# A change to a kernel

A Trainium2 kernel in raw Bass. Each change is traced through the code before it is run; then its result is given, and at the end why.

## The inputs

From the reference program:

~~~python
kernel_name = 'mk_early_fusion_embed_d1_tok_img768_r4_867a82'
~~~

The reference program's inputs, by name, type and shape:

~~~text
x: float32 [32, 3, 96, 96]
x_txt: int32 [32, 128]
L0_tok_stem_w: float32 [96, 3, 4, 4]
L0_tok_stem_b: float32 [96]
L0_tok_bn1_g: float32 [96]
L0_tok_bn1_b: float32 [96]
L0_tok_bn1_m: float32 [96]
L0_tok_bn1_v: float32 [96]
L0_tok_off_w: float32 [32, 96, 4, 4]
L0_tok_off_b: float32 [32]
L0_tok_dcn_w: float32 [192, 96, 4, 4]
L0_tok_dcn_b: float32 [192]
L0_tok_bn2_g: float32 [192]
L0_tok_bn2_b: float32 [192]
L0_tok_bn2_m: float32 [192]
L0_tok_bn2_v: float32 [192]
L0_txt_weight: float32 [50257, 192]
L0_attn_Wq: float32 [192, 192]
L0_attn_bq: float32 [192]
L0_attn_Wk: float32 [192, 192]
L0_attn_bk: float32 [192]
L0_attn_Wv: float32 [192, 192]
L0_attn_bv: float32 [192]
L0_attn_Wo: float32 [192, 192]
L0_attn_bo: float32 [192]
L0_ffn_w1: float32 [512, 192, 16]
L0_ffn_w2: float32 [192, 512, 16]
~~~

## The kernel

This version passes the check below. Parts that the changes do not touch are left out, as marked.

~~~python
from contextlib import ExitStack
import concourse.bass as bass
from concourse import mybir
ALU = mybir.AluOpType
ACT = mybir.ActivationFunctionType
F32 = mybir.dt.float32
F32R = mybir.dt.float32r
BF16 = mybir.dt.bfloat16
I32 = mybir.dt.int32
AX_X = mybir.AxisListType.X
P = 128
B = 32
D = 192
# ... lines 14 to 20 left out
VIS = HO * HO
TXT = 128
TOK = VIS + TXT
ROWS = TOK // 2
PAIRS = B // 2
# ... lines 26 to 30 left out
PIXC = ROWC * HS
# ... lines 32 to 37 left out
HID = 512
# ... lines 39 to 49 left out
    def __init__(self, engine, sem, base=0):
        self.engine, self.sem, self.base, self.n = engine, sem, base, 0
# ... lines 52 to 64 left out
    def sem(name):
        return stack.enter_context(nc.semaphore(name))
# ... lines 67 to 74 left out
def fold_norm(nc, dve, s, pow_done, rows, std, inv, half):
    bias, gamma, beta, mean, var = (rows[:, j, :] for j in range(5))
    s.run(nc.vector.tensor_scalar(std[:, :], var, EPS, None, ALU.add))
    dve.wait_ge(pow_done, 1)
    s.run(nc.vector.tensor_tensor(half[:, :], inv[:, :], inv[:, :], ALU.mult))
    s.run(nc.vector.tensor_tensor(half[:, :], half[:, :], std[:, :], ALU.mult))
    s.run(nc.vector.tensor_scalar(half[:, :], half[:, :], -0.5, 1.5, ALU.mult, ALU.add))
    s.run(nc.vector.tensor_tensor(inv[:, :], inv[:, :], half[:, :], ALU.mult))
    s.run(nc.vector.tensor_tensor(inv[:, :], inv[:, :], gamma, ALU.mult))
    s.run(nc.vector.tensor_tensor(std[:, :], bias, mean, ALU.subtract))
    s.run(nc.vector.tensor_tensor(std[:, :], std[:, :], inv[:, :], ALU.mult))
    s.run(nc.vector.tensor_tensor(std[:, :], std[:, :], beta, ALU.add))
    return std[:, :]
def stem_phase(nc, patches, stem_w, cvec, hT_all, pix_scr, txt_idx, table, txt_scr):
    with ExitStack() as stack:
        sb, ps, sem = memories(nc, stack)
# ... lines 91 to 171 left out
        def _(dve):
# ... lines 173 to 175 left out
            nc.vector.tensor_tensor(w[0:PATCH, :], w[0:PATCH, :], inv[0:PATCH, :], ALU.mult).then_inc(w_ready, 1)
            nc.vector.tensor_copy(w[KPAD:KPAD + 1, :], shift[KPAD:KPAD + 1, :]).then_inc(w_ready, 1)
            def image(t, u, first):
# ... lines 179 to 188 left out
                s.run(nc.vector.tensor_scalar(q_scale[:, u:u + 1], q_amax[:, u:u + 1], 1e-8, 1.0 / QMAX,
                                              ALU.max, ALU.mult))
# ... lines 191 to 193 left out
                s.run(nc.vector.tensor_scalar(q[:, :], e[:, :], q_rec[:, u:u + 1], MAGIC, ALU.mult, ALU.add))
                s.run(nc.vector.tensor_scalar(q[:, :], q[:, :], MAGIC, -QMAX, ALU.subtract, ALU.max))
                s.run(nc.vector.tensor_scalar(q[:, :], q[:, :], QMAX, q_scale[:, u:u + 1], ALU.min, ALU.mult))
                s.run(nc.vector.tensor_tensor(q[:, :], q[:, :], e[:, :], ALU.subtract))
                nc.vector.tensor_tensor(q[:, :], e[:, :], q[:, :], ALU.add).then_inc(q_done, 1)
# ... lines 199 to 204 left out
        def _(pe):
            pe.wait_ge(w_ready, 2)
            pe.wait_ge(ones_set, 2)
            def image(t, u, first):
# ... lines 209 to 215 left out
                for c in range(NPIXC):
                    last = nc.tensor.matmul(pix[0:PIXC, u, c * C1:(c + 1) * C1],
                                            x[0:KPAD + 1, c * PIXC:(c + 1) * PIXC], w[0:KPAD + 1, :],
                                            start=True, stop=True)
                last.then_inc(stem_done, 1)
# ... lines 221 to 226 left out
        def _(act):
            def image(t, u, first):
# ... lines 229 to 232 left out
                nc.scalar.activation(y, chan[0:C1, u % 2, :, 0:PIX // 2], ACT.Copy, scale=SLOPE).then_inc(scaled, 1)
                nc.scalar.activation(by_pixel[u][0:PIXC, :], pix[0:PIXC, u % 2, 0:NPIXC * C1], ACT.Copy,
# ... lines 235 to 240 left out
def offset_phase(nc, off_w, off_vec, grid, hT_all, pos_scr):
    GI = 8
    NG = B // GI
    C2 = 2 * TAPS
    with ExitStack() as stack:
        sb, ps, sem = memories(nc, stack)
# ... lines 247 to 267 left out
        def _(pe):
            pe.wait_ge(weights_in, 48)
            taps = hT_all[0:C1, :].rearrange("p (b i r j s) -> p r s b i j", b=B, i=HO, r=K, j=HO, s=K)
            for kk in range(TAPS):
                for g in range(NG):
                    last = nc.tensor.matmul(acc[g * C2:(g + 1) * C2, 0:GI * VIS], w[0:C1, kk, :],
                                            taps[:, kk // K, kk % K, g * GI:(g + 1) * GI],
                                            start=(kk == 0), stop=(kk == TAPS - 1))
            last.then_inc(conv_done, 1)
        @block.vector
        def _(dve):
            dve.wait_ge(weights_in, 48)
            dve.wait_ge(conv_done, 1)
            nc.vector.scalar_tensor_tensor(pos[:, :], acc[:, 0:GI * VIS], bias[:, 0:1], base[:, :],
                                           ALU.add, ALU.add).then_inc(pos_ready, 1)
def sample_phase(nc, pos_scr, pix_neg, pix_scr, samp_all):
    S2 = SAMPLES // 2
    with ExitStack() as stack:
        sb, ps, sem = memories(nc, stack)
# ... lines 287 to 326 left out
        def _(dve):
            def weigh(t, u, first):
# ... lines 329 to 334 left out
                nc.vector.tensor_tensor(wt[0:PIXC, u], dy[u][0:PIXC],
                                        hx[u][0:PIXC, :].rearrange("p (a n) -> p a n", a=1)
                                        .to_broadcast([PIXC, NPIXC, SAMPLES]), ALU.mult).then_inc(weights, 1)
# ... lines 338 to 343 left out
        def _(act):
# ... lines 345 to 355 left out
            def store(t, u):
                act.wait_ge(product, 2 * t + u + 1)
                nc.scalar.activation(
                    samp_all[0:C1, :, bass.ds((2 * t + u) * VIS, VIS)],
                    acc[0:C1, u, :, 0:S2].rearrange("p h (k n) -> p h k n", n=VIS), ACT.Copy).then_inc(stored, 1)
# ... lines 361 to 369 left out
        def _(pe):
            def image(t, u, first):
# ... lines 372 to 375 left out
                for half in range(2):
                    for c in range(NPIXC):
                        rows = PIXC if c < NPIXC - 1 else LASTPIX
                        last = nc.tensor.matmul(acc[0:C1, u, half, 0:S2], h[u][0:rows, c * C1:(c + 1) * C1],
                                                wt[0:rows, u, c, half * S2:(half + 1) * S2],
                                                start=(c == 0), stop=(c == NPIXC - 1))
                last.then_inc(product, 1)
# ... lines 383 to 387 left out
def deform_phase(nc, dcn_w, vec, samp_all, vis_scr):
    with ExitStack() as stack:
        sb, ps, sem = memories(nc, stack)
# ... lines 391 to 421 left out
        def _(pe):
            pe.wait_ge(vectors_in, 32)
            for t in range(VT):
                if t >= 4:
                    pe.wait_ge(step, 3 * (t - 4) + 1)
                for kk in range(TAPS):
                    last = nc.tensor.matmul(acc[:, t % 4, 0:D], samp_all[0:C1, kk, t * P:(t + 1) * P],
                                            w[0:C1, kk, :], start=(kk == 0), stop=(kk == TAPS - 1))
                last.then_inc(product, 1)
        @block.vector
        def _(dve):
# ... lines 433 to 436 left out
            for t in range(VT):
                dve.wait_ge(product, t + 1)
                y = tok[:, t, :]
                s.run(nc.vector.tensor_tensor(y, acc[:, t % 4, 0:D], inv[:, :], ALU.mult))
                s.run(nc.vector.tensor_tensor(y, y, shift, ALU.add))
                s.run(nc.vector.scalar_tensor_tensor(y, y, SLOPE, y, ALU.mult, ALU.max))
                dve.sem_inc(tok_ready, 1)
def layer_stats(nc, dve, s, held, x, stats, mv, ve):
# ... lines 445 to 448 left out
    for n in range(4):
        last = s.mark(nc.vector.bn_aggr(mv[0:ROWS, n, :], stats[0:ROWS, n, :]))
    s.after(last)
    s.mark(nc.vector.tensor_scalar(ve[0:ROWS, :], mv[0:ROWS, :, 1], EPS, None, ALU.add))
def layer_rest(nc, dve, s, pow_done, pow_count, x, xn, mv, ve, rstd, tmp):
    s.n = LN_VAR
    dve.wait_ge(pow_done, pow_count)
    s.run(nc.vector.tensor_tensor(tmp[0:ROWS, :], rstd[0:ROWS, :], rstd[0:ROWS, :], ALU.mult))
    s.run(nc.vector.tensor_tensor(tmp[0:ROWS, :], tmp[0:ROWS, :], ve[0:ROWS, :], ALU.mult))
    s.run(nc.vector.tensor_scalar(tmp[0:ROWS, :], tmp[0:ROWS, :], -0.5, 1.5, ALU.mult, ALU.add))
    s.run(nc.vector.tensor_tensor(rstd[0:ROWS, :], rstd[0:ROWS, :], tmp[0:ROWS, :], ALU.mult))
    for n in range(4):
        last = nc.vector.tensor_scalar(xn[0:ROWS, n, 0:D], x[0:ROWS, n, :], mv[0:ROWS, n, 0:1],
                                       rstd[0:ROWS, n:n + 1], ALU.subtract, ALU.mult)
        if n < 3:
            s.mark(last)
    return last
LN_VAR = 9
LN_STEPS = 16
def attend_phase(nc, a, vis_scr, txt_scr, h_scr, w_raw, w1_in):
# ... lines 469 to 471 left out
    with ExitStack() as stack:
        sb, ps, sem = memories(nc, stack)
# ... lines 474 to 570 left out
        def _(pool):
# ... lines 572 to 582 left out
            def pair(tt, u):
# ... lines 584 to 588 left out
                pool.tensor_tensor(resid[u][0:ROWS], x[u][0:ROWS],
                                   bo[0:ROWS, :, :].to_broadcast([ROWS, 4, D]), ALU.add).then_inc(resid_ready, 1)
# ... lines 591 to 596 left out
        def _(dve):
# ... lines 598 to 621 left out
            def low(at, count, dst, high, factor):
                bank, c = at
                cols = dst.shape[-1]
                dve.wait_ge(split, count)
                nc.vector.scalar_tensor_tensor(dst, high.bitcast(F32), factor, xb[:, bank, 0:cols], ALU.mult,
                                               ALU.add).then_inc(emptied[bank], 1)
            def low_q(u, g, at, count):
                low(at, count, q1[u][:, g, :], qh[:, g, :], minus_low[:, 0:1])
            def low_k(u, g, at, count):
                low(at, count, k2[u][:, g, :], k1[u][:, g, :], -1.0)
            def low_max(at, count):
                low(at, count, mT[:], mh[:], minus_low[:, 1:2])
# ... lines 634 to 639 left out
            def invert(g, at):
                bank, c = at
                dve.wait_ge(emptied[bank], c + 1)
                cols = slice(g * TOK, (g + 1) * TOK)
                nc.vector.reciprocal(rec[:, cols], total[:, cols]).then_inc(inverted, 1)
            def weigh(a, at):
# ... lines 646 to 648 left out
                nc.vector.tensor_tensor(oT[:], xb[:, bank, 0:SC].rearrange("p (g n) -> p g n", n=TOK),
                                        rec[:].rearrange("p (g n) -> p g n", n=TOK), ALU.mult).then_inc(emptied[bank], 1)
            def residual(u, i, at):
                bank, c = at
                dve.wait_ge(filled[bank], c + 1)
                nc.vector.tensor_tensor(h2[u][0:ROWS, 2 * i:2 * i + 2, :],
                                        xb[0:ROWS, bank, 0:2 * D].rearrange("p (n d) -> p n d", n=2),
                                        resid[u][0:ROWS, 2 * i:2 * i + 2, :], ALU.add).then_inc(emptied[bank], 1)
# ... lines 657 to 721 left out
        def _(act):
            act.wait_ge(const_in, CONSTS)
            def turned(i, at):
# ... lines 725 to 727 left out
                nc.scalar.activation(xT[0:rows, i, :], xb[0:rows, bank, 0:PT], ACT.Copy).then_inc(emptied[bank], 1)
            def high(dst, at):
                bank, c = at
                act.wait_ge(filled[bank], c + 1)
                nc.scalar.activation(dst, xb[:, bank, 0:dst.shape[-1]], ACT.Copy).then_inc(split, 1)
            def sums(at):
                bank, c = at
                act.wait_ge(filled[bank], c + 1)
                nc.scalar.activation(total[:], xb[:, bank, 0:SC], ACT.Copy).then_inc(emptied[bank], 1)
# ... lines 737 to 741 left out
            def pair(tt, u, more=True):
                t = 2 * tt + u
                v = 1 - u
                for i in range(2):
                    for q in range(4):
                        expo(2 * t + i, q)
                        if i == 0 and more:
# ... lines 749 to 751 left out
                            if q == 2:
                                for g in range(2):
                                    high(qh[:, g, :], use(t, Q[g]))
                    if i == 0 and more:
                        high(qh[:, 2, :], use(t, Q[2]))
                    sums(use(t, SUM[i]))
                    if i == 0 or more:
                        high(mh[:], use(t, MAX[i]))
                    if i == 0 and more:
                        for g in range(HG):
                            high(k1[v][:, g, :], use(t, K_[g]))
            for i in range(2):
                turned(i, start(START["X"][i]))
            for g in range(HG):
                high(qh[:, g, :], start(START["Q"][g]))
            for g in range(HG):
                high(k1[0][:, g, :], start(START["K"][g]))
            high(mh[:], start(START["MAX"]))
# ... lines 770 to 777 left out
        def _(pe):
# ... lines 779 to 789 left out
            def turn_x(t, i, at):
# ... lines 791 to 795 left out
                for n in range(4):
                    last = nc.tensor.transpose(xb[0:rows, bank, n * ROWS:(n + 1) * ROWS],
                                               xn[0:ROWS, n, d:d + rows], ident[0:ROWS, 0:ROWS])
                last.then_inc(filled[bank], 1)
# ... lines 800 to 804 left out
            def values(i, at):
                bank = claim(at)
                for n in range(2):
                    cols = slice((2 * i + n) * ROWS, (2 * i + n + 1) * ROWS)
                    y = xb[0:ROWS, bank, n * D:(n + 1) * D]
                    nc.tensor.matmul(y, xT[0:D0, 0, cols], wv[0:D0, 0, :], start=True, stop=False)
                    last = nc.tensor.matmul(y, xT[0:D1 + 1, 1, cols], wv[0:D1 + 1, 1, :], start=False, stop=True)
                last.then_inc(filled[bank], 1)
            def queries_scores(a, u, i, q, first=False):
# ... lines 814 to 819 left out
                for g in range(HG):
                    for k in (k1[u], k2[u]):
                        for j in range(2):
                            r = slice(64 * h + 32 * j, 64 * h + 32 * j + 32)
                            last = nc.tensor.matmul(sc[0:ROWS, j, g * TOK:(g + 1) * TOK],
# ... lines 825 to 827 left out
                last.then_inc(by_query, 1)
            def keys_scores(a, u, i, q, first=False):
# ... lines 830 to 835 left out
                for g in range(HG):
                    for k in (k1[u], k2[u], None):
                        for j in range(2):
# ... lines 839 to 842 left out
                            last = nc.tensor.matmul(tp[0:ROWS, 2 * h + j, g * TOK:(g + 1) * TOK], left, right,
                                                    start=False, stop=(g == HG - 1 and k is None))
                last.then_inc(by_key, 1)
            def turn_max(a, at):
                bank = claim(at)
                pe.wait_ge(doubled, a + 1)
                for n in range(2):
                    last = nc.tensor.transpose(xb[:, bank, n * ROWS:(n + 1) * ROWS],
                                               mx[0:ROWS, n, :, :].rearrange("p j g -> p (j g)"),
                                               ident[0:ROWS, 0:ROWS])
                last.then_inc(filled[bank], 1)
            def mix(u, i, at, sums):
                bank = claim(at)
                for g in range(HG):
                    for c in range(2):
                        for j in range(4):
                            left = ones[0:ROWS, :] if sums else va[u][0:ROWS, 2 * i + c, 4 * g + j, :]
                            last = nc.tensor.matmul(xb[32 * j:32 * j + 32, bank, g * TOK:(g + 1) * TOK], left,
                                                    prT[0:ROWS, c, HG * j + g, :], start=(c == 0), stop=(c == 1))
                last.then_inc(filled[bank], 1)
            def project_out(at, mixed):
                bank = claim(at)
                read(mixed)
                for n in range(2):
                    for g in range(HG):
                        last = nc.tensor.matmul(xb[0:ROWS, bank, n * D:(n + 1) * D], oT[:, g, n * ROWS:(n + 1) * ROWS],
                                                wo[:, g, :], start=(g == 0), stop=(g == HG - 1))
                last.then_inc(filled[bank], 1)
# ... lines 871 to 884 left out
                            queries_scores(a + 1, w, 1 - i, q)
                        if i == 0 and more and q == 0:
                            for j in range(2):
                                turn_x(t + 1, j, use(t, X[j]))
                        if q == 1:
                            if i == 1:
                                project_out(use(t, Y[1]), use(t, MIX[0]))
                            elif not first:
                                project_out(use(t, Y[0]), use(t - 1, MIX[1]))
                        if q == 2 and more:
                            if i == 0:
                                read(use(t, X[0]), use(t, X[1]))
                                for g in range(2):
                                    project(wq, g, use(t, Q[g]))
                            else:
                                values(0, use(t, V[0]))
                    if i == 0 and more:
                        project(wq, 2, use(t, Q[2]))
                    pe.wait_ge(exped, 4 * a + 4)
                    mix(u, i, use(t, SUM[i]), True)
                    if nxt:
                        turn_max(a + 1, use(t, MAX[i]))
                    if more:
                        if i == 0:
                            for g in range(HG):
                                project(wk, g, use(t, K_[g]))
                        else:
                            values(1, use(t, V[1]))
                    if i == 0:
                        read(*(start(START["V"][j]) if first else use(t - 1, V[j]) for j in range(2)))
                    mix(u, i, use(t, MIX[i]), False)
            for j in range(2):
                turn_x(0, j, start(START["X"][j]))
            read(*(start(START["X"][j]) for j in range(2)))
            for g in range(HG):
                project(wq, g, start(START["Q"][g]))
            for g in range(HG):
                project(wk, g, start(START["K"][g]))
            for i in range(2):
                values(i, start(START["V"][i]))
            read(start(START["K"][1]), start(START["K"][2]))
            for q in range(4):
                queries_scores(0, 0, 0, q, True)
            turn_max(0, start(START["MAX"]))
            pair(0, 0, first=True)
            pair(0, 1)
            with pe.Fori(1, PAIRS // 2 - 1) as tt:
                for u in range(2):
                    pair(tt, u)
            pair(PAIRS // 2 - 1, 0)
            pair(PAIRS // 2 - 1, 1, more=False)
            project_out(use(PAIRS, Y[0]), use(PAIRS - 1, MIX[1]))
def spline_phase(nc, a, h_scr, hid_scr, out, w_raw, w1_in):
    S1 = 6
    W2X = 2 * D0
    MC = HID // P
    HALVES = 8
    RING = 4
    HALF = S1 // 2
    HC = HALF * PT
    C1_ = S1 * PT
    CH = HID // P
    C2_ = 4 * HID
    SPLIT = HID
    L1F, L1U = 2 * HALVES, HALVES
    with ExitStack() as stack:
        sb, ps, sem = memories(nc, stack)
        layer1_low = [("spline1_weights_low", [P, HALVES, HALF * HID], F32R)]
# ... lines 953 to 962 stand in the diff
                      [(f"spline2_f_high{i}", [P, SPLIT], F32R) if n == 0 else
                       (f"spline2_f{i}", [P, C2_ - SPLIT], F32) for i in range(RING) for n in range(2)])
        f_high, f_rest = f2[0::2], f2[1::2]
        n_, t_, a_, b_ = ([sb(f"spline_{k}{u}", [P, C2_]) for u in range(2)] for k in ("n", "t", "a", "b"))
        bias1 = sb("spline1_offset", [P, S1])
        bias2 = sb("spline2_offset", [P, 4])
        fold = sb("spline_fold", [P, 3])
        ident = sb("spline1_identity", [P, P])
        minus_half = sb("spline1_half", [P, 4])
        x = sb("spline1_x", [P, 4, D])
        xn = sb("spline1_xn", [P, 4, W2X])
        stats, mv = sb("spline1_stats", [P, 4, 6]), sb("spline1_mv", [P, 4, 2])
        ve, rstd, tmp = (sb(f"spline1_{k}", [P, 4]) for k in ("ve", "rstd", "tmp"))
        hid = [sb(f"spline1_hid{m}", [P, PT]) for m in range(MC)]
# ... lines 977 to 983 stand in the diff
        y = [x[:, 2 + u, :] for u in range(2)]
        dve_held, pool_held = sem("spline1_dve_held"), sem("spline1_pool_held")
        const_in, half_set, fold_set = sem("spline_const_in"), sem("spline1_half_set"), sem("spline_fold_set")
        w_high_ready, w_low_ready = sem("spline1_w_high"), sem("spline1_w_low")
        w2_in = [sem(f"spline2_w_in{i}") for i in range(4)]
        w2_high_ready, w2_ready = sem("spline2_w_high"), sem("spline2_w_ready")
        x_in = sem("spline1_x_in")
        ln, pow_done, xn_ready, twice = (sem(f"spline1_{k}") for k in ("ln", "pow", "xn_ready", "twice"))
        xT_ready = sem("spline1_xT_ready")
        s_ready, n_ready, fold_ready, t_ready = (sem(f"spline_{k}") for k in ("s_ready", "n_ready", "fold_ready", "t_ready"))
        a2_ready, b_ready, b2_ready = (sem(f"spline_{k}") for k in ("a2_ready", "b_ready", "b2_ready"))
        outer_ready, inner_ready, v_ready = (sem(f"spline_{k}") for k in ("outer", "inner", "v_ready"))
        high_ready, low_ready = sem("spline_high_ready"), sem("spline_low_ready")
        f_ready, f_used = sem("spline_f_ready"), sem("spline_f_used")
        summed, emptied = sem("spline1_summed"), sem("spline1_emptied")
# ... lines 999 to 1005 stand in the diff
        def _(sp):
            sp.dma_start(ident[:], a["identity"]).then_inc(const_in, 16)
            sp.dma_start(bias1[:], a["spline1_bias"]).then_inc(const_in, 16)
            sp.dma_start(bias2[:], a["spline2_bias"]).then_inc(const_in, 16)
            def load(t):
                sp.dma_start(x[0:ROWS], h_scr[bass.ds(t * PT, PT), :].rearrange("(n p) d -> p n d", p=ROWS)
                             ).then_inc(x_in, 16)
            def reload(t):
                sp.wait_ge(xn_ready, t)
                load(t)
            def leave(t):
                for m in range(MC):
                    sp.wait_ge(emptied, MC * t + m + 1)
                    sp.dma_start(hid_scr[:, m, bass.ds(t * PT, PT)], hid[m][:]).then_inc(hid_out[m], 16)
            def load_x(q, u):
                sp.dma_start(x2[u], hid_scr[:, :, bass.ds(q * P, P)]).then_inc(x2_in[u], 16)
            def load_h(q, u):
                sp.dma_start(h[u], h_scr[bass.ds(q * P, P), :]).then_inc(h_in[u], 16)
            load(0)
            reload(1)
            reload(2)
            with sp.Fori(0, PAIRS - 3) as t:
                reload(t + 3)
                leave(t)
            leave(PAIRS - 3)
            sp.wait_ge(xT_ready, PAIRS)
            sp.wait_ge(twice, PAIRS)
            for m in range(MC):
                sp.wait_ge(hid_out[m], 16)
            for u in range(2):
                load_x(u, u)
            sp.wait_ge(xn_ready, PAIRS)
            for u in range(2):
                load_h(u, u)
            leave(PAIRS - 2)
            for i in range(4):
                sp.wait_ge(f_used, HALVES * (PAIRS - 1) + 2 * i + 2)
                sp.dma_start(w2[:, i], a["w2"][:, i]).then_inc(w2_in[i], 16)
            def move_x(q, u):
                sp.wait_ge(s_ready, S1 * PAIRS + 4 * q + 4)
                load_x(q + 2, u)
            def move_h(q, u, more=True):
                sp.wait_ge(y_ready, q + 1)
                sp.dma_start(out[bass.ds(q * P, P), :], y[u]).then_inc(y_out[u], 16)
                if more:
                    load_h(q + 2, u)
            for m in range(MC):
                sp.wait_ge(hid_out[m], 16 * (PAIRS - 1))
            move_x(0, 0)
            leave(PAIRS - 1)
            move_x(1, 1)
            for m in range(MC):
                sp.wait_ge(hid_out[m], 16 * PAIRS)
            with sp.Fori(1, OT // 2 - 1) as tt:
                for u in range(2):
                    move_x(2 * tt + u, u)
                    move_h(2 * tt + u - 2, u)
            move_x(OT - 3, 0)
            move_h(OT - 5, 0)
            move_h(OT - 4, 1)
            move_h(OT - 3, 0)
            move_h(OT - 2, 1, False)
            move_h(OT - 1, 0, False)
            sp.wait_ge(y_out[0], 16 * (OT // 2 + 1))
            sp.wait_ge(y_out[1], 16 * (OT // 2))
        @block.gpsimd
        def _(pool):
            pool.memset(minus_half[:, :], -0.5).then_inc(half_set, 1)
# ... lines 1074 to 1089 left out
        def _(dve):
            def norm_in(t):
                dve.wait_ge(x_in, 16 * t + 16)
                layer_stats(nc, dve, Step(dve, ln, LN_STEPS * t), dve_held, x, stats, mv, ve)
            def norm_out(t, first=False):
                if not first:
                    dve.wait_ge(xT_ready, t)
                layer_rest(nc, dve, Step(dve, ln, LN_STEPS * t), pow_done, t + 1, x, xn, mv, ve, rstd,
                           tmp).then_inc(xn_ready, 1)
            def weight_low(j):
                dve.wait_ge(w_high_ready, j + 1)
                nc.vector.tensor_tensor(w_low[:, j, :], w_raw[:, j, :], w_high[:, j, :].bitcast(F32),
                                        ALU.subtract).then_inc(w_low_ready, 1)
            def outer(g, u, cols):
                dve.wait_ge(a2_ready, g + 1)
                nc.vector.scalar_tensor_tensor(a_[u][:, 0:cols], t_[u][:, 0:cols], 2.0, a_[u][:, 0:cols],
                                               ALU.subtract, ALU.mult).then_inc(outer_ready, 1)
            def inner(g, u, cols):
                dve.wait_ge(b2_ready, g + 1)
                nc.vector.scalar_tensor_tensor(b_[u][:, 0:cols], t_[u][:, 0:cols], 1.0, b_[u][:, 0:cols],
                                               ALU.subtract, ALU.mult).then_inc(inner_ready, 1)
            def value(g, u, cols):
                dve.wait_ge(outer_ready, g + 1)
                dve.wait_ge(inner_ready, g + 1)
                nc.vector.tensor_tensor(b_[u][:, 0:cols], b_[u][:, 0:cols], a_[u][:, 0:cols],
                                        ALU.subtract).then_inc(v_ready, 1)
            def low1(k, u):
                dve.wait_ge(high_ready, k + 1)
                nc.vector.tensor_tensor(t_[u][:, 0:C1_].bitcast(F32R), b_[u][:, 0:C1_], a_[u][:, 0:C1_],
                                        ALU.subtract).then_inc(low_ready, 1)
            def low2(q, u):
                dve.wait_ge(high_ready, PAIRS + q + 1)
                nc.vector.tensor_tensor(v_low[u][:], b_[u][:, 0:SPLIT], v_high[u][:].bitcast(F32),
                                        ALU.subtract).then_inc(low_ready, 1)
            def take1(k, u, j, first):
                i, half = divmod(j, 2)
                cols = slice(half * HC, (half + 1) * HC)
                if j == 0:
                    dve.wait_ge(low_ready, k + 1)
                if not (first and j < RING):
                    dve.wait_ge(f_used, HALVES * k + j - RING + 1)
                for part, v in enumerate((a_[u], t_[u])):
                    nc.vector.scalar_tensor_tensor(f[j % RING][:, part * HC:(part + 1) * HC], n_[u][:, cols], MAGIC + i,
                                                   v[:, cols], ALU.is_equal, ALU.mult).then_inc(f_ready, 1)
            def take2(q, u, i):
                if i == 0:
                    dve.wait_ge(low_ready, PAIRS + q + 1)
                dve.wait_ge(f_used, L1U * PAIRS + 4 * q + i - RING + 1)
                for dst, n, v in ((f_high[i], n_[u][:, 0:SPLIT], v_high[u][:].bitcast(F32)),
                                  (f_low[i], n_[u][:, 0:SPLIT], v_low[u][:].bitcast(F32)),
                                  (f_rest[i], n_[u][:, SPLIT:C2_], b_[u][:, SPLIT:C2_])):
                    nc.vector.scalar_tensor_tensor(dst[:], n, MAGIC + i, v, ALU.is_equal, ALU.mult).then_inc(f_ready, 1)
            def tile1(tt, u, first=False, more=True, more2=True):
                k, v = 2 * tt + u, 1 - u
                for j in range(HALVES):
                    take1(k, u, j, first)
                    if first and j < 4:
                        weight_low(j + 4)
                    if more2 and j == 4:
                        norm_in(k + 2)
                    if j == 5:
                        if more2:
                            norm_out(k + 2)
                        outer(k + 1, v, C1_ if more else C2_)
                    if j == 6:
                        inner(k + 1, v, C1_ if more else C2_)
                        value(k + 1, v, C1_ if more else C2_)
                if more:
                    low1(k + 1, v)
                else:
# ... lines 1160 to 1166 stand in the diff
                take2(q, u, 0)
                if more:
                    outer(PAIRS + q + 1, v, C2_)
                take2(q, u, 1)
                if more:
                    inner(PAIRS + q + 1, v, C2_)
                take2(q, u, 2)
                if more:
                    value(PAIRS + q + 1, v, C2_)
                if first:
                    dve.wait_ge(f_used, W2_LOW_FREE)
                    weight2_low(0)
                take2(q, u, 3)
                if first:
                    for i in range(1, 4):
                        weight2_low(i)
                if more:
                    low2(q + 1, v)
                if not first:
                    leave(tt - 1 if u == 0 else tt, q - 1, v, early)
            def leave(tt, q, u, early):
                dve.wait_ge(f_used, L1U * PAIRS + 4 * q + 4)
# ... lines 1189 to 1194 stand in the diff
            norm_out(0, True)
            weight_low(0)
            norm_in(1)
            norm_out(1)
            for j in range(1, 4):
                weight_low(j)
            outer(0, 0, C1_)
            inner(0, 0, C1_)
            value(0, 0, C1_)
            low1(0, 0)
            tile1(0, 0, True)
            tile1(0, 1)
            with dve.Fori(1, PAIRS // 2 - 1) as tt:
                for u in range(2):
                    tile1(tt, u)
            tile1(PAIRS // 2 - 1, 0, more2=False)
            tile1(PAIRS // 2 - 1, 1, more=False, more2=False)
            tile2(0, 0, True)
            tile2(0, 1, early=True)
            tile2(1, 0, early=True)
            tile2(1, 1)
            with dve.Fori(2, OT // 2) as tt:
                for u in range(2):
                    tile2(tt, u)
            tile2(OT // 2, 0, more=False)
            leave(OT // 2, OT - 1, 0, False)
        @block.scalar
        def _(act):
            act.wait_ge(const_in, 48)
            act.wait_ge(fold_set, 3)
            def weight_high(j):
                act.wait_ge(w1_in, 16)
                nc.scalar.activation(w_high[:, j, :], w_raw[:, j, :], ACT.Copy).then_inc(w_high_ready, 1)
            def folds(g, src, t, cols):
                nc.scalar.activation(t[:, 0:cols], src[:, 0:cols], ACT.Abs, bias=fold[:, 0:1],
                                     scale=4.0).then_inc(fold_ready, 1)
                act.wait_ge(fold_ready, 2 * g + 1)
                nc.scalar.activation(t[:, 0:cols], t[:, 0:cols], ACT.Abs, bias=fold[:, 1:2]).then_inc(fold_ready, 1)
                act.wait_ge(fold_ready, 2 * g + 2)
                nc.scalar.activation(t[:, 0:cols], t[:, 0:cols], ACT.Abs, bias=fold[:, 2:3]).then_inc(t_ready, 1)
            def square_outer(g, u, cols):
                act.wait_ge(t_ready, g + 1)
                nc.scalar.activation(a_[u][:, 0:cols], t_[u][:, 0:cols], ACT.Square, bias=2.0,
                                     scale=-1.0).then_inc(a2_ready, 1)
            def square_inner(g, u, cols):
                nc.scalar.activation(b_[u][:, 0:cols], t_[u][:, 0:cols], ACT.Relu, bias=1.0,
                                     scale=-1.0).then_inc(b_ready, 1)
                act.wait_ge(b_ready, g + 1)
                nc.scalar.activation(b_[u][:, 0:cols], b_[u][:, 0:cols], ACT.Square, scale=2.0).then_inc(b2_ready, 1)
            def round_in(u, src, cols):
                nc.scalar.activation(n_[u][:, 0:cols], src[:, 0:cols], ACT.Copy, bias=MAGIC).then_inc(n_ready, 1)
            def basis1(k, u, first=False):
                act.wait_ge(xT_ready, k + 1)
                if not first:
                    act.wait_ge(f_ready, L1F * (k - 1))
                for r in range(S1):
                    nc.scalar.activation(t_[u][:, r * PT:(r + 1) * PT], xT[:, r // 4, 0:PT], ACT.Identity,
                                         bias=bias1[:, r:r + 1], scale=SPL_SCALE).then_inc(s_ready, 1)
                act.wait_ge(s_ready, S1 * (k + 1))
                round_in(u, t_[u], C1_)
                folds(k, t_[u], t_[u], C1_)
                square_outer(k, u, C1_)
                square_inner(k, u, C1_)
            def high1(k, u):
                act.wait_ge(v_ready, k + 1)
                nc.scalar.activation(a_[u][:, 0:C1_].bitcast(F32R), b_[u][:, 0:C1_], ACT.Copy).then_inc(high_ready, 1)
            def position(tt, q, u, dst):
                act.wait_ge(x2_in[u], 16 * tt + 16)
                for r in range(4):
                    nc.scalar.activation(dst[:, r * HID:(r + 1) * HID].rearrange("p (c n) -> p c n", c=CH), x2[u],
                                         ACT.Identity, bias=bias2[:, r:r + 1], scale=SPL_SCALE).then_inc(s_ready, 1)
                act.wait_ge(s_ready, S1 * PAIRS + 4 * q + 4)
            def before2(tt, q, u):
                act.wait_ge(n_ready, PAIRS + q)
                position(tt, q, u, s_)
                act.wait_ge(v_ready, PAIRS + q - 1)
                folds(PAIRS + q, s_, t_[u], C2_)
                square_outer(PAIRS + q, u, C2_)
            def after2(q, u):
                act.wait_ge(f_ready, L1F * PAIRS + 12 * (q - 1))
                round_in(u, s_, C2_)
                square_inner(PAIRS + q, u, C2_)
            def high2(q, u):
                act.wait_ge(v_ready, PAIRS + q + 1)
# ... lines 1279 to 1285 stand in the diff
                        act.wait_ge(summed, (MC - 1) * t + m + 1)
                    else:
                        act.wait_ge(f_used, HALVES * t + HALVES)
                    if not first:
                        act.wait_ge(hid_out[m], 16 * t)
                    nc.scalar.activation(hid[m][:], acc[:, m, 0:PT], ACT.Copy, scale=1.0 / 6.0).then_inc(emptied, 1)
            for j in range(4):
                weight_high(j)
            basis1(0, 0, True)
            for j in range(4, 6):
                weight_high(j)
            high1(0, 0)
            for j in range(6, 8):
                weight_high(j)
            basis1(1, 1, True)
            high1(1, 1)
            def tile1(tt, u, first=False):
                k = 2 * tt + u
                empty(k - 2, first)
                basis1(k, u)
                high1(k, u)
            tile1(1, 0, True)
            tile1(1, 1)
            with act.Fori(2, PAIRS // 2) as tt:
                for u in range(2):
                    tile1(tt, u)
            empty(PAIRS - 2)
            act.wait_ge(f_ready, L1F * (PAIRS - 1))
            position(0, 0, 0, t_[0])
            round_in(0, t_[0], C2_)
            folds(PAIRS, t_[0], t_[0], C2_)
            square_outer(PAIRS, 0, C2_)
            square_inner(PAIRS, 0, C2_)
            act.wait_ge(f_used, S_FREE)
# ... lines 1320 to 1326 stand in the diff
            weight2_high(2)
            before2(1, 2, 0)
            empty(PAIRS - 1)
            weight2_high(3)
            high2(1, 1)
            def tile2(tt, u):
                q = 2 * tt + u
                after2(q, u)
                before2(tt + 1 if u else tt, q + 1, 1 - u)
                high2(q, u)
            tile2(1, 0)
            with act.Fori(1, OT // 2 - 1) as tt:
                tile2(tt, 1)
                tile2(tt + 1, 0)
            tile2(OT // 2 - 1, 1)
            after2(OT - 1, 0)
            high2(OT - 1, 0)
        @block.tensor
        def _(pe):
            def turn(t, first=False):
                pe.wait_ge(xn_ready, t + 1)
                pe.wait_ge(twice, t + 1)
                if not first:
                    pe.wait_ge(s_ready, S1 * t)
                for i in range(2):
                    for n in range(4):
                        last = nc.tensor.transpose(xT[:, i, n * ROWS:(n + 1) * ROWS],
                                                   xn[0:ROWS, n, i * D0:(i + 1) * D0], ident[0:ROWS, 0:ROWS])
                last.then_inc(xT_ready, 1)
            def layer1(k, first=False, more=True):
                for j in range(HALVES):
                    if first:
                        pe.wait_ge(w_low_ready, j + 1)
                    pe.wait_ge(f_ready, L1F * k + 2 * j + 2)
                    for m in range(MC):
                        if j == 0 and not first:
                            pe.wait_ge(emptied, MC * (k - 1) + m + 1)
                        for r in range(HALF):
                            start, stop = j == 0 and r == 0, j == HALVES - 1 and r == HALF - 1
                            at = r * HID + m * P
                            high, low = w_high[:, j, at:at + P], w_low[:, j, at:at + P]
                            x_high, x_low = (f[j % RING][:, part * HC + r * PT:part * HC + (r + 1) * PT]
                                              for part in range(2))
                            z = acc[:, m, 0:PT]
                            nc.tensor.matmul(z, high, x_high, start=start, stop=False)
                            nc.tensor.matmul(z, high, x_low, start=False, stop=False)
                            last = nc.tensor.matmul(z, low, x_high, start=False, stop=stop)
                        if j == HALVES - 1 and m < MC - 1:
                            last.then_inc(summed, 1)
                    last.then_inc(f_used, 1)
                    if j == 4 and more:
                        turn(k + 2)
            def layer2(q, u, first=False):
                z = acc2[:, u, 0:D]
                for i in range(4):
                    if first and u == 0:
                        pe.wait_ge(w2_in[i], 16)
                        pe.wait_ge(w2_ready, i + 1)
                    pe.wait_ge(f_ready, L1F * PAIRS + 12 * q + 3 * i + 3)
                    if i == 0 and not first:
                        pe.wait_ge(y_ready, q - 1)
                    for r in range(4 * CH):
# ... lines 1389 to 1397 stand in the diff
                                                    start=False, stop=stop)
                    last.then_inc(f_used, 1)
            pe.wait_ge(const_in, 48)
            turn(0, True)
            turn(1)
            layer1(0, True)
            with pe.Fori(1, PAIRS - 2) as k:
                layer1(k)
            layer1(PAIRS - 2, more=False)
            layer1(PAIRS - 1, more=False)
            for u in range(2):
                layer2(u, u, True)
            with pe.Fori(1, OT // 2) as tt:
                for u in range(2):
                    layer2(2 * tt + u, u)
            layer2(OT - 1, 0)
def program(nc, a, out):
    def scratch(name, *shape):
        return nc.dram_tensor(name, shape, F32, kind="Internal").ap()
    txt_scr = scratch("txt_scr", B * TXT, D)
    pos_scr = scratch("pos_scr", B, 2 * SAMPLES)
    pix_scr = scratch("pix_scr", B, PIXC, NPIXC * C1)
    vis_scr = scratch("vis_scr", B * VIS, D)
    h_scr = scratch("h_scr", ALL, D)
    tokens(nc, a, txt_scr, pos_scr, pix_scr, vis_scr)
    hid_scr = scratch("hid_scr", P, HID // P, ALL)
    with ExitStack() as stack:
        sb, ps, sem = memories(nc, stack)
        w1_in = sem("spline1_w_in")
        with nc.sbuf_tensor("spline1_weights_raw", [P, 8, 3 * HID], F32) as w_raw:
            attend_phase(nc, a, vis_scr, txt_scr, h_scr, w_raw, w1_in)
        spline_phase(nc, a, h_scr, hid_scr, out.rearrange("b n d -> (b n) d"), w_raw, w1_in)
def tokens(nc, a, txt_scr, pos_scr, pix_scr, vis_scr):
    with ExitStack() as stack:
        hT_all = memories(nc, stack)[0]("stem_by_channel", [P, B * PIX])
        stem_phase(nc, a["patches"], a["stem_w"], a["stem_vec"], hT_all, pix_scr,
                   a["txt_idx"], a["table"], txt_scr)
        offset_phase(nc, a["off_w"], a["off_bias"], a["off_grid"], hT_all, pos_scr)
    with ExitStack() as stack:
        samp_all = memories(nc, stack)[0]("samples", [P, TAPS, B * VIS])
        sample_phase(nc, pos_scr, a["pix_neg"], pix_scr, samp_all)
        deform_phase(nc, a["dcn_w"], a["dcn_vec"], samp_all, vis_scr)
def layouts(i):
    import numpy as np
    f32 = np.float32
    def rep(*v):
        v = np.stack([np.asarray(x) for x in v])
        return np.broadcast_to(v[None], (P,) + v.shape)
    x = np.asarray(i["x"])
    tap = np.arange(TAPS)
    at = np.arange(HO) * K
    grid = np.zeros((TAPS, 2, HO, HO), f32)
    grid[:, 0] = at[None, :, None] + (tap // K)[:, None, None]
    grid[:, 1] = at[None, None, :] + (tap % K)[:, None, None]
    p = np.arange(PIXC)
    def chunks(w):
        r = np.zeros((P, 2) + w.shape[1:], w.dtype)
        r[:, 0], r[0:D1, 1] = w[0:D0], w[D0:D]
        return r
    def heads(w):
        w = w.reshape(w.shape[:-1] + (HG, 4, DH))
        return np.concatenate([w, w], -1).reshape(w.shape[:-3] + (HG, P))
    def biased(w, b):
        r = chunks(w)
        r[D1, 1] = b
        return r
    w = {k: np.asarray(v) for k, v in i.items() if k.startswith("L0_attn")}
    dist = np.abs(np.arange(P)[:, None, None] + ROWS * np.arange(2)[:, None] - np.arange(TOK))
# ... lines 1466 to 1475 left out
    return {
        "w1": w1t,
        "w2": w2t,
# ... lines 1479 to 1512 left out
~~~

## The check

Each version is built for the chip and then run in the instruction-level simulator with its race detector on. The run must end, and the outputs must be finite and agree with the reference within bounds. A version can fail by a data race, a semaphore race, a deadlock, NaN or inf, wrong values, a read of memory that it has not written, or a refusal by the build. The simulator fills memory that was never written with NaN and refuses most reads of bytes that still belong to an earlier tile.

## Change 1, to the kernel above

~~~diff
--- before.py
+++ after.py
@@ -953,10 +953,10 @@
         layer2_spare = ([(f"spline2_f_low{i}", [P, SPLIT], F32R) for i in range(RING)] +
                         [(f"spline2_v_{k}{u}", [P, SPLIT], F32R) for k in ("high", "low") for u in range(2)] +
                         [("spline2_s", [P, C2_], F32)] +
-                        [(f"spline2_weights_{k}", [P, 4, CH, D], F32R) for k in ("high", "low")])
+                        [("spline2_weights_split", [P, 4, CH, 2, D], F32R)])
         (w_low,), spare = share(nc, stack, layer1_low, layer2_spare)
         f_low, v_high, v_low, s_ = spare[0:4], spare[4:6], spare[6:8], spare[8]
-        w2_high, w2_low = spare[9:11]
+        w2_split = spare[9]
         (w2,), (w_high,) = share(nc, stack, [("spline2_weights", [P, 4, 4 * CH, D], F32)],
                                  [("spline1_weights_high", [P, HALVES, HALF * HID], F32R)])
         f, f2 = share(nc, stack, [(f"spline1_f{i}", [P, C2_], F32R) for i in range(RING)],
@@ -977,7 +977,7 @@
         acc = ps("spline1_acc", [P, MC, 512])
         xT = ps("spline1_xT", [P, 2, 512])
         acc2 = ps("spline2_acc", [P, 2, 512])
-        S_FREE, W2_FREE, W2_LOW_FREE = (HALVES * (PAIRS - 1) + j for j in (4, 6, 8))
+        S_FREE, W2_LOW_FREE = HALVES * (PAIRS - 1) + 4, HALVES * PAIRS
         x2 = [xn[:].rearrange("p n d -> p (n d)")[:, u * HID:(u + 1) * HID].rearrange("p (c n) -> p c n", c=CH)
               for u in range(2)]
         h = [x[:, u, :] for u in range(2)]
@@ -999,7 +999,7 @@
         hid_out = [sem(f"spline1_hid_out{m}") for m in range(MC)]
         x2_in = [sem(f"spline2_x_in{u}") for u in range(2)]
         h_in = [sem(f"spline2_h_in{u}") for u in range(2)]
-        y_ready = sem("spline2_y_ready")
+        h_added, y_ready = sem("spline2_h_added"), sem("spline2_y_ready")
         y_out = [sem(f"spline2_y_out{u}") for u in range(2)]
         block = stack.enter_context(nc.Block())
         @block.sync
@@ -1160,7 +1160,7 @@
                     low2(0, 0)
             def weight2_low(i):
                 dve.wait_ge(w2_high_ready, i + 1)
-                nc.vector.tensor_tensor(w2_low[:, i], w2[:, i, 0:CH, :], w2_high[:, i].bitcast(F32),
+                nc.vector.tensor_tensor(w2_split[:, i, :, 1, :], w2[:, i, 0:CH, :], w2_split[:, i, :, 0, :].bitcast(F32),
                                         ALU.subtract).then_inc(w2_ready, 1)
             def tile2(tt, u, first=False, more=True, early=False):
                 q, v = 2 * tt + u, 1 - u
@@ -1189,6 +1189,9 @@
                 dve.wait_ge(h_in[u], 16 * tt + 16)
                 if not early:
                     dve.wait_ge(y_out[u], 16 * tt)
+                nc.vector.scalar_tensor_tensor(h[u], acc2[:, u, D:2 * D], 1.0 / 6.0, h[u], ALU.mult,
+                                               ALU.add).then_inc(h_added, 1)
+                dve.wait_ge(h_added, q + 1)
                 nc.vector.scalar_tensor_tensor(y[u], acc2[:, u, 0:D], 1.0 / 6.0, h[u], ALU.mult,
                                                ALU.add).then_inc(y_ready, 1)
             norm_in(0)
@@ -1279,7 +1282,8 @@
                 nc.scalar.activation(v_high[u][:], b_[u][:, 0:SPLIT], ACT.Copy).then_inc(high_ready, 1)
             def weight2_high(i):
                 act.wait_ge(w2_in[i], 16)
-                nc.scalar.activation(w2_high[:, i], w2[:, i, 0:CH, :], ACT.Copy).then_inc(w2_high_ready, 1)
+                act.wait_ge(f_used, HALVES * (PAIRS - 1) + 5 + i)
+                nc.scalar.activation(w2_split[:, i, :, 0, :], w2[:, i, 0:CH, :], ACT.Copy).then_inc(w2_high_ready, 1)
             def empty(t, first=False):
                 for m in range(MC):
                     if m < MC - 1:
@@ -1320,7 +1324,6 @@
             high2(0, 0)
             act.wait_ge(f_ready, L1F * PAIRS)
             before2(0, 1, 1)
-            act.wait_ge(f_used, W2_FREE)
             weight2_high(0)
             weight2_high(1)
             after2(1, 1)
@@ -1389,9 +1392,10 @@
                         cols = slice(r * P, (r + 1) * P)
                         start, stop = i == 0 and r == 0, i == 3 and r == 4 * CH - 1
                         if r < CH:
-                            nc.tensor.matmul(z, f_high[i][:, cols], w2_high[:, i, r, :], start=start, stop=False)
-                            nc.tensor.matmul(z, f_high[i][:, cols], w2_low[:, i, r, :], start=False, stop=False)
-                            last = nc.tensor.matmul(z, f_low[i][:, cols], w2_high[:, i, r, :], start=False, stop=False)
+                            nc.tensor.matmul(acc2[:, u, 0:2 * D], f_high[i][:, cols],
+                                             w2_split[:, i, r].rearrange("p s o -> p (s o)"), start=start, stop=False)
+                            last = nc.tensor.matmul(z, f_low[i][:, cols], w2_split[:, i, r, 0, :],
+                                                    start=False, stop=False)
                         else:
                             cols = slice((r - CH) * P, (r - CH + 1) * P)
                             last = nc.tensor.matmul(z, f_rest[i][:, cols], w2[:, i, r, :],
~~~

### Trace

**Step 1. The diff, hunk by hunk.**
- Hunk 1: the two tensors `spline2_weights_high` and `spline2_weights_low`, each `[P, 4, CH, D]`, become one `spline2_weights_split`, `[P, 4, CH, 2, D]` F32R, at `spare[9]`.
- Hunk 2: `W2_FREE` goes. `S_FREE` and `W2_LOW_FREE` are written in another form.
- Hunk 3: new semaphore `h_added`.
- Hunk 4: `weight2_low` reads plane 0 and writes plane 1 of the split tensor.
- Hunk 5: `leave` gains an op that adds `acc2[:, u, D:2*D]/6` into `h[u]`, then waits on `h_added`.
- Hunk 6: `weight2_high(i)` gains a wait on `f_used` at `HALVES*(PAIRS-1)+5+i` and writes plane 0.
- Hunk 7: the ACT wait on `W2_FREE` is removed.
- Hunk 8: the two matmuls with `f_high` become one of 2*D columns into `acc2[:, u, 0:2*D]`. The `f_low` matmul reads plane 0.

**Step 2. Space and aliasing.** Per partition, `spline1_weights_low` is 8 * 3 * 512 * 4 = 49152 bytes. The spare list is `f_low` 4 * 2048 = 8192, `v_*` 4 * 2048 = 8192, `s_` 2048 * 4 = 8192, and the split tensor 4 * 4 * 2 * 192 * 4 = 24576. The sum is 49152, the same as before with 2 * 12288 for the weights. Indices: 4 + 4 + 1 entries precede the last, so `spare[9]` is the split tensor. The body of `share` is left out; packing in list order agrees with the old thresholds, since the old high tensor at 24576..36864 covers `w_low[4]` and `w_low[5]` and waited for +6.

**Step 3. Is each block of the split tensor free when ACT writes it?** One `w_low[:, j]` is 1536 * 4 = 6144 bytes. One split block is 4 * 2 * 192 * 4 = 6144 bytes, starting at 24576 + 6144*i. Block i therefore lies exactly on `w_low[4+i]`. With PAIRS = 16, the last `layer1(15)` raises `f_used` to 120 + j + 1 after half j. Half 4+i gives 125+i, and the new wait is `HALVES * (PAIRS - 1) + 5 + i` = 125+i. For i = 0, 1, 2, 3 that is 125, 126, 127, 128. The increment sits on the last matmul of the half, and matmuls complete in program order, so all readers of `w_low[:, 4+i]` are done. The removed wait of 126 guarded only this region; the region of `s_` keeps `act.wait_ge(f_used, S_FREE)` at 124.

**Step 4. Does plane 1 have the same protection?** `weight2_low(0)` follows `dve.wait_ge(f_used, W2_LOW_FREE)`, where HALVES*PAIRS = 128, equal to the old 120 + 8. All of `w_low` is finished then. It reads plane 0 after `w2_high_ready` reaches i+1, which ACT raises in order 0, 1, 2, 3. ACT writes only plane 0 and DVE only plane 1, so the bytes written are disjoint.

**Step 5. Can the later ACT waits hang?** ACT passes `f_ready >= L1F * PAIRS` before `before2(0, 1, 1)`, so every layer-1 feature has been made. PE in `layer1(15)` needs only `f_ready` and `emptied` up to MC*15, which `empty(PAIRS - 2)` has issued earlier on ACT. PE thus reaches 128 without further ACT work. `weight2_high(2)` now needs 127 and comes before `before2(1, 2, 0)`; nothing that leads to 127 depends on that call. `weight2_high(3)` already waited for a load that starts at `f_used` 128. On DVE, `weight2_low(0)` needs `w2_high_ready` 1, which needs `w2_in[0]` (at 122) and 125. No cycle appears.

**Step 6. Does PE see complete weights?** In the first tile PE waits for `w2_in[i]` and `w2_ready >= i + 1`. `w2_ready` comes from `weight2_low(i)`, which itself follows the high part. Both planes of block i are written before the 384-column read, including `i = 0`. Later tiles follow on the same engine.

**Step 7. Is the wide matmul legal?** `w2_split[:, i, r]` is `[P, 2, 192]`, contiguous, so the rearrange gives `[P, 384]`. The output is 384 fp32, 1536 bytes, inside the 2048-byte bank `acc2[:, u]`. Both inputs are F32R and both planes are written as F32R by ACT and DVE. The weight operand stays `[P, 128]`.

**Step 8. Does accumulation stay sound with two widths?** At i = 0, r = 0 the wide matmul has `start=True`, clears the bank's bits and writes columns 0..383. The `f_low` matmul adds into 0..191. At r = 1 the wide one has `start=False`, finds bits set on all 384 columns and adds. Columns 192..383 receive 16 additions of high features times low weights. No other matmul starts in that bank during the tile. Those columns never see `stop=True`: might the read be invalid? The Trainium skill's PSUM page says `last_mm` acts like flag 0 and changes nothing observable on hardware, so on the chip the data is the full sum once the matmuls finish.

**Step 9. Is the result the same sum?** Formerly column d held high*high + high*low + low*high + rest. Now 0..191 holds all but high*low, and 192..383 holds that. `leave` computes h + part2/6, then part1/6 + that. Every term occurs once; only rounding order changes, at fp32 level.

**Step 10. The new DVE pair.** The first op reads PSUM once and `h[u]`, and writes `h[u]` in place at matching elements. The next op reads `h[u]`: a same-engine read after write, which needs a semaphore. `dve.wait_ge(h_added, q + 1)` supplies it. Counts: `tile2(0,1)` calls leave with q = 0, value 1; `tile2(1,0)` gives q = 1, value 2; in the loop tt = 2, u = 0 gives q = 3, value 4, after q = 2 in `tile2(1,1)`. The final call has q = OT-1, value OT. Each q occurs once in order, with DVE the only incrementer.

**Step 11. Does the new write to `h[u]` meet a DMA?** The load of `h[u]` is awaited by `h_in[u] >= 16 * tt + 16` before the op. The next load, `load_h(q + 2, u)`, follows `sp.wait_ge(y_ready, q + 1)`. `y_ready` comes from the second op, issued after the first completed, so both the write and the read are ordered. `h` is `x[:, 0:2]` and `y` is `x[:, 2:4]`, hence the store of `y` does not touch it.

**Step 12. PSUM reuse.** The new read follows `f_used >= L1U * PAIRS + 4*q + 4`, after the whole tile. PE enters tile q+2 in the same bank after `y_ready >= q + 1`, which covers both DVE reads. Meanwhile PE writes the other bank.

**Step 13. Names and counts.** No printed line still uses `W2_FREE`, `w2_high` or `w2_low`; lines 1074 to 1089 (pool) are left out and not judged. One more semaphore stands beside about fifty in this phase, against the 256 on the core, of which some are reserved.

**Step 14. Weighing.** No fault was found. The riskiest access is the early ACT write of block i over `w_low[4+i]`, closed by the wait at `HALVES * (PAIRS - 1) + 5 + i`. The second is the unstopped half of the bank, closed on the chip by the `last_mm` rule. The forecast is that the version passes.

Verdict before the run: it passes the check (chance of passing: 91 in 100).

### Result

The version passed the check. It also gave the right result on a Trainium2 chip.

## Why change 1 passed

A near version failed with a data race:

~~~text
RaceCondition: Single-core race (core 0)
WRITE(spline2_weights_split) without proper synchronization with prior op READ(spline1_weights_low) which is PE instruction #12011, but this WRITE is only synchronized with PE instructions through #12008.
Prior Instruction I-8352 :  PE Matmult out=[dt.float32@spline1_acc_set:[[2048, 128], [1, 328]]] in=[dt.float32r@spline1_f2_set:[[2048, 128], [1, 328]], dt.float32r@spline1_weights_low_set+9216:[[12288, 128], [1, 128]]] start_tensor_calc=False stop_tensor_calc=False tile_size=(128, 128) tile_position=(0, 0) 
[cut]
~~~

From that version to this one:

~~~diff
--- before.py
+++ after.py
@@ -978,5 +978,5 @@
         xT = ps("spline1_xT", [P, 2, 512])
         acc2 = ps("spline2_acc", [P, 2, 512])
-        S_FREE, W2_FREE, W2_LOW_FREE = (HALVES * (PAIRS - 1) + j for j in (4, 6, 8))
+        S_FREE, W2_LOW_FREE = HALVES * (PAIRS - 1) + 4, HALVES * PAIRS
         x2 = [xn[:].rearrange("p n d -> p (n d)")[:, u * HID:(u + 1) * HID].rearrange("p (c n) -> p c n", c=CH)
               for u in range(2)]
@@ -1283,4 +1283,5 @@
             def weight2_high(i):
                 act.wait_ge(w2_in[i], 16)
+                act.wait_ge(f_used, HALVES * (PAIRS - 1) + 5 + i)
                 nc.scalar.activation(w2_split[:, i, :, 0, :], w2[:, i, 0:CH, :], ACT.Copy).then_inc(w2_high_ready, 1)
             def empty(t, first=False):
@@ -1324,5 +1325,4 @@
             act.wait_ge(f_ready, L1F * PAIRS)
             before2(0, 1, 1)
-            act.wait_ge(f_used, W2_FREE)
             weight2_high(0)
             weight2_high(1)
~~~

The riskiest place is the memory under `spline2_weights_split`. With list-order packing in the left-out `share`, it starts at byte 24576. Each block is 4 * 2 * 192 * 4 = 6144 bytes, so block i lies on `w_low[:, 4 + i]`. PE reads that slice in half j = 4 + i of the last `layer1`, and `last.then_inc(f_used, 1)` then brings `f_used` to 125 + i. `act.wait_ge(f_used, HALVES * (PAIRS - 1) + 5 + i)` waits for exactly that value: 125, 126, 127, 128. The Trainium skill's tensor-engine page says matmuls complete in program order, so the count covers every earlier reader. Plane 1 is written later, behind `dve.wait_ge(f_used, W2_LOW_FREE)` at 128.

The near version had one wait, `act.wait_ge(f_used, W2_FREE)`, at 120 + 6 = 126, which covers only `w_low[:, 4]` and `w_low[:, 5]`. The message names a read at `spline1_weights_low_set+9216`, and 9216 = 6 * 1536 elements, which is `w_low[:, 6]`. The racing write is therefore likely `weight2_high(2)`, which needs 127. The last ordered PE instruction, #12008, is likely the end of half 5. #12011 is then the third matmul of half 6, its first use of `low`. The rule that a write needs an order after the earlier read comes from the message; the thresholds come from the code.

The trace in hindsight. Step 3 decided it. It matched each block to one `w_low` slice and found waits of 125 to 128, each equal to the count after that slice's last read. Step 5 then showed that the later waits close no cycle. Step 2 rested on the left-out body of `share`. The near version's message confirms that the split tensor overlaps `w_low[:, 6]`, though it does not print the address of the write. Step 13 left the unprinted pool lines unjudged. The simulator pass settles the doubt about a hang in the check, and the separate chip run gave the right result.

To carry over. When two tensors that reuse dead memory are merged into one interleaved tensor, recompute which old slice each new block covers, and check that the wait before each write reaches the count after that slice's last read. A threshold that fitted the old layout may cover only the first blocks.
